# A change to a kernel

A Trainium2 kernel in raw Bass. Each change is traced through the code before it is run; then its result is given, and at the end why.

## The inputs

From the reference program:

~~~python
kernel_name = 'mk_flamingo_gated_d2_seqx_r8_b441f3'
~~~

The reference program's inputs, by name, type and shape:

~~~text
x: float32 [64, 128, 128]
ctx_1024: float32 [64, 77, 128]
mask_Bx1xSxS2_if1: int32 [64, 1, 128, 77]
mask_BxS2_ff1: float32 [64, 77]
g_xattn: float32 [2]
g_ffn: float32 [2]
L0_xattn_Wv: float32 [128, 128]
L0_xattn_Wk: float32 [128, 128]
L0_xattn_Wq: float32 [128, 128]
L0_xattn_Wo: float32 [128, 128]
L0_xattn_bo: float32 [128]
L0_ffn_router_w: float32 [128, 8]
L0_ffn_up_w: float32 [8, 128, 512]
L0_ffn_down_w: float32 [8, 512, 128]
L1_xattn_Wq: float32 [128, 128]
L1_xattn_bq: float32 [128]
L1_xattn_Wk: float32 [128, 128]
L1_xattn_bk: float32 [128]
L1_xattn_Wv: float32 [128, 128]
L1_xattn_bv: float32 [128]
L1_xattn_Wo: float32 [128, 128]
L1_xattn_bo: float32 [128]
L1_ffn_rw1: float32 [128, 512]
L1_ffn_rb1: float32 [512]
L1_ffn_rw2: float32 [512, 8]
L1_ffn_rb2: float32 [8]
L1_ffn_W1: float32 [8, 128, 512]
L1_ffn_b1: float32 [8, 512]
L1_ffn_W2: float32 [8, 512, 128]
L1_ffn_b2: float32 [8, 128]
~~~

## The kernel

This version passes the check below. Parts that the changes do not touch are left out, as marked.

~~~python
from contextlib import ExitStack
import numpy as np
import concourse.bass as bass
from concourse import mybir
F32 = mybir.dt.float32
F16 = mybir.dt.float16
BF16 = mybir.dt.bfloat16
I32 = mybir.dt.int32
ALU = mybir.AluOpType
ACT = mybir.ActivationFunctionType
AX = mybir.AxisListType.X
B, S, D = 64, 128, 128
K2 = 77
H, HD = 16, 8
G = 4
E, HID = 8, 512
C = HID // 128
TB = 4
# ... lines 19 to 24 stand in the diff
EPS = 1e-5
BQ, BK, BV, BO1, BO0, B2, RB2 = 0, 512, 1024, 1152, 1280, 1408, 1408 + E * D
NBIAS = RB2 + E
C_ID, C_NQ, C_NK, C_SEL, C_UP, C_LOW, C_HALF, C_EPS = 0, 128, 129, 130, 133, 197, 261, 265
NCONST = C_EPS + TB
def wait(eng, sem, value):
    if isinstance(value, int) and value <= 0:
        return
    eng.wait_ge(sem, value)
def loaded(i, p):
    return 8 * (i - p) + 16
def flamingo(nc, x, ctx_in, mask0, mask1, gates_in, consts, wq, wk, wv, wo, biases, rw0, up, down, rw1, rw2, b1, rb1, out):
    with ExitStack() as ctx:
        def sb(name, shape, dt):
            return ctx.enter_context(nc.sbuf_tensor(name, shape, dt))
        def sem(name):
            return ctx.enter_context(nc.semaphore(name))
        made = {}
        def shared_sem(name):
            if name not in made:
                made[name] = sem(name)
            return made[name]
        x_all = sb("x_all", [128, B, D], F32)
        cst = sb("cst", [128, NCONST], F32)
        ident_bf = sb("ident_bf", [128, 128], BF16)
        ones_all = sb("ones_all", [128, 128], BF16)
        ones_bf = ones_all[0:3, :]
        tg = sb("tg", [128, 4], F32)
# ... lines 53 to 56 left out
        bias_bf = sb("bias_bf", [3, NBIAS], BF16)
# ... lines 58 to 64 left out
        rw0_hl = sb("rw0_hl", [128, 2, E], F16)
        rw1_hl = sb("rw1_hl", [128, 2, HID], F16)
        rw2_hl = sb("rw2_hl", [128, 2, C, E], F16)
# ... lines 68 to 73 left out
        xn = sb("xn", [128, 2, D], F32)
# ... lines 75 to 79 left out
        v_s = sb("v_s", [K2, 2, H, 32], F32)
        mx = sb("mx", [128, H], F32)
        sd = sb("sd", [128, 4, G, K2], F32)
        NP, NPT = H * K2, H * 128
        shared = sb("shared", [128, max(NP + NPT, 2 * C * TOK)], F32)
        p_s = shared[:, 0:NP].rearrange("q (j g k) -> q j g k", j=4, g=G)
        pt_s = shared[0:K2, NP:NP + NPT].rearrange("k (j g q) -> k j g q", j=4, g=G)
# ... lines 87 to 93 stand in the diff
        h32 = sb("h32", [128, C, TOK], F32)
        h_hl = shared[:, 0:2 * C * TOK].bitcast(F16).rearrange("p (a t c n) -> p a t c n", a=2, t=2, c=C)
        lg = sb("lg", [128, TB, E], F32)
        cmp_a = sb("cmp_a", [128, TB, E, E], F32)
        cmp_b = sb("cmp_b", [128, TB, E, E], F32)
        rank = sb("rank", [128, TB, E], F32)
        lmax = sb("lmax", [128, TB], F32)
        lsum = sb("lsum", [128, TB], F32)
        gate = sb("gate", [128, B, E], F32)
        ps_s = ctx.enter_context(nc.psum_tensor("ps_s", [128, 4, 512], F32))
        ps_a = ctx.enter_context(nc.psum_tensor("ps_a", [128, 512], F32))
        ps_b = ctx.enter_context(nc.psum_tensor("ps_b", [128, 512], F32))
        ps_6 = ctx.enter_context(nc.psum_tensor("ps_6", [128, 512], F32))
        ps_7 = ctx.enter_context(nc.psum_tensor("ps_7", [128, 512], F32))
        ident = cst[:, C_ID:C_ID + 128]
# ... lines 109 to 112 left out
        progs = {k: [] for k in ("sp", "act", "dve", "pool", "pe")}
        def setup_sp(sp):
            sp.dma_start(cst[:, :], consts).then_inc(m["setup_ld"], 16)
            sp.dma_start(tg[:, :], gates_in.partition_broadcast(128)).then_inc(m["setup_ld"], 16)
# ... lines 117 to 130 left out
        rb1_f = small_w[:, o:o + C]
# ... lines 132 to 149 left out
        def setup_dve(dve):
# ... lines 151 to 157 left out
            nc.vector.tensor_scalar(wq_s[:, :, :, :], wq_s[:, :, :, :], float(INV), None, ALU.mult).then_inc(m["const_ok"], 1)
# ... lines 159 to 180 left out
            sp.wait_ge(m["const_ok"], NCONST_OK)
            for k in range(3):
                sp.dma_start(pen1[k:k + 1, :, :], pen_parts[:, k, :]).then_inc(m["pen_moved"], 16)
        def attention(layer):
            o = layer * B
            n = ("x_ld0", "x_ld1", "ctx_ld0", "ctx_ld1", "mask_ld0", "mask_ld1", "pen", "st1", "st2", "st3", "st4", "xn", "xct", "xct_ev", "q", "q_hi", "q_st",
                 "kv", "v_ev", "k_hi", "k_st", "s", "mx", "sd", "p", "pt0", "pt1", "pt2", "pt3", "pe0", "pe1", "pe2", "pe3",
# ... lines 188 to 195 stand in the diff
                    sp.dma_start(x_all[:, bass.ds(i - o, 1), :], x[bass.ds(i - o, 1), :, :].rearrange("b s d -> s b d")).then_inc(s[f"x_ld{p}"], 16)
                wait(sp, s["xct"], xct_of(i - 2))
                sp.dma_start(ctx_s[:, p, :], ctx_in[bass.ds(i - o, 1), :, :].rearrange("b s d -> s (b d)")).then_inc(s[f"ctx_ld{p}"], 16)
                if layer == 0:
                    wait(sp, s["pen"], i - 1)
                    sp.dma_start(mask_s[:, p, :], mask0[bass.ds(i - o, 1), 0, :, :].rearrange("b s k -> s (b k)")).then_inc(s[f"mask_ld{p}"], 16)
            def sp_prog(sp):
# ... lines 203 to 209 stand in the diff
                    pen_sp(sp)
                with sp.Fori(o + 2, o + B - 1, 2) as i:
                    load(sp, i, 0)
                    load(sp, i + 1, 1)
            def pool_batch(pool, i, p):
                if layer == 0:
                    wait(pool, s[f"mask_ld{p}"], loaded(i, p))
                    wait(pool, s["s"], i - 1)
                wait(pool, s["st2"], i + 1)
                nc.gpsimd.tensor_tensor(rstd[:, p, :], mv[:, p, 1:2], cst[:, C_EPS:C_EPS + 1], ALU.add).then_inc(s["st3"], 1)
                if layer == 0:
# ... lines 221 to 234 stand in the diff
                pe.wait_ge(s[f"ctx_ld{p}"], loaded(i, p))
                nc.tensor.transpose(ps_7[:, 128:256], xn[:, p, :], ident)
                return nc.tensor.transpose(ps_7[:, 256:256 + K2], ctx_s[:, p, :], ident[0:K2, 0:K2])
            def prob_transposes(j, sem_):
                ps = (ps_a, ps_b)[j % 2]
# ... lines 240 to 249 stand in the diff
                        o_ = ps_6[:, g * 128:(g + 1) * 128]
                        mm = nc.tensor.matmul(o_, wq_s[:, layer, g, :], xc_t[:, p, 128:256], start=True, stop=layer == 0)
                        if layer:
                            mm = nc.tensor.matmul(o_, bias_bf[:, BQ + g * 128:BQ + (g + 1) * 128], ones_bf[:, :], start=False, stop=True)
                    mm.then_inc(s["q"], 1)
                if tail:
                    pe.wait_ge(s["pe2"], t + 1)
                    pe.wait_ge(s["pe3"], t + 1)
                    for g in range(G):
                        for j in range(4):
# ... lines 260 to 266 stand in the diff
                        nc.tensor.matmul(o_, wk_s[:, layer, g, :], xc_t[:, p, 256:256 + K2], start=True, stop=layer == 0)
                        if layer:
                            nc.tensor.matmul(o_, bias_bf[:, BK + g * 128:BK + (g + 1) * 128], ones_bf[:, 0:K2], start=False, stop=True)
                    o_ = ps_6[0:K2, G * K2:G * K2 + 128]
                    mm = nc.tensor.matmul(o_, xc_t[:, p, 256:256 + K2], wv_s[:, layer, :], start=True, stop=layer == 0)
                    if layer:
                        mm = nc.tensor.matmul(o_, ones_bf[:, 0:K2], bias_bf[:, BV:BV + 128], start=False, stop=True)
                    mm.then_inc(s["kv"], 1)
                if tail:
                    pe.wait_ge(s["u_ev"], t + 1)
                    wait(pe, s["x_new"], t)
                    for g in range(G):
                        mm = nc.tensor.transpose(ps_7[:, g * 128:(g + 1) * 128], u_s[:, g, :], ident)
                    mm.then_inc(s["ut"], 1)
                if mid:
                    pe.wait_ge(s["p"], k + 1)
# ... lines 283 to 302 stand in the diff
                            nc.tensor.matmul(o_, ident_bf[:, :], pen0[:, p:p + 1, :].broadcast_to([128, G, K2]), start=True, stop=True)
                        else:
                            nc.tensor.matmul(o_, ones_all[:, :], pen1[:, bass.ds(i - o, 1), :].broadcast_to([128, G, K2]), start=True, stop=True)
                    for g in range(G):
                        for j in range(4):
                            r = 32 * j
                            mm = nc.tensor.matmul(ps_s[:, j, g * K2:(g + 1) * K2], q_st[r:r + 32, g, :], k_st[r:r + 32, g, :],
                                                  start=False, stop=True, skip_group_check=True)
                    mm.then_inc(s["s"], 1)
                if tail:
                    pe.wait_ge(s["xct_ev"], xct_of(i + 1))
                    nc.tensor.matmul(ps_7[:, 0:128], xc_t[:, q, 0:128], wo_s[:, layer, :], start=True, stop=False)
                    bo = BO1 if layer else BO0
                    nc.tensor.matmul(ps_7[:, 0:128], ones_bf[:, :], bias_bf[:, bo:bo + 128], start=False, stop=True).then_inc(s["o"], 1)
                if mid:
# ... lines 318 to 333 stand in the diff
                    pe.wait_ge(m["const_ok"], NCONST_OK)
# ... lines 335 to 368 stand in the diff
                    nc.scalar.activation(pt_s[:, j, :, :].rearrange("k g q -> k (g q)"), ps[0:K2, :], ACT.Copy).then_inc(s[f"pe{j}"], 1)
# ... lines 370 to 388 stand in the diff
                if layer == 0:
                    wait(dve, s[f"x_ld{p}"], loaded(i, p))
                wait(dve, s["xn"], i - 1)
                nc.vector.bn_stats(stats[:, p, :], xb).then_inc(s["st1"], 1)
            def norm_aggregate(p):
                nc.vector.bn_aggr(mv[:, p, :], stats[:, p, :]).then_inc(s["st2"], 1)
            def normalise(dve, i, p, n):
                wait(dve, s["st1"], n)
                wait(dve, s["st4"], i + 1)
# ... lines 398 to 420 stand in the diff
                    nc.vector.reciprocal(rden[:, :], ut[:, :, HD]).then_inc(s["rden"], 1)
# ... lines 422 to 453 stand in the diff
            progs["pe"].append(pe_prog)
            progs["act"].append(act_prog)
# ... lines 456 to 592 stand in the diff
        def experts(layer):
            o = layer * NBLK
            n = ("w_ld", "w_hi", "w_lo", "up", "h_ev", "h_hi", "h_lo", "y", "x_new")
            s = {k: shared_sem("f_" + k) for k in n}
            ups = [shared_sem(f"f_up{c}") for c in range(C)]
# ... lines 598 to 607 stand in the diff
            def split_weights(act, dve):
                for k, dst in enumerate((up_hl[:, :, :, :], down_hl[:, :, :, :, :].rearrange("p t e c d -> p t e (c d)"))):
                    if act is not None:
                        act.wait_ge(s["w_ld"], 16 * (2 * layer + k + 1))
                        nc.scalar.activation(dst[:, 0], stage[:, :, :], ACT.Copy).then_inc(s["w_hi"], 1)
                    else:
                        dve.wait_ge(s["w_hi"], 2 * layer + k + 1)
                        nc.vector.tensor_tensor(dst[:, 1], stage[:, :, :], dst[:, 0], ALU.subtract).then_inc(s["w_lo"], 1)
            def pe_prog(pe):
                pe.wait_ge(m["phase_end"], base)
                pe.wait_ge(s["w_lo"], 2 * layer + 2)
                def up_products(i, e, u):
                    for c in range(C):
                        wait(pe, evs[c], u)
                        for k, (a, w) in enumerate(((0, 0), (1, 0), (0, 1))):
                            mm = nc.tensor.matmul(ps_s[:, c, :], up_hl[:, w, e, c * 128:(c + 1) * 128],
                                                  xt_hl[:, a, bass.ds((i - o) * TOK, TOK)], start=k == 0, stop=k == 2)
                        mm.then_inc(ups[c], 1)
                def down_products(e, u):
                    ps = (ps_a, ps_b)[e % 2]
                    pe.wait_ge(los[C - 1], u + 1)
                    wait(pe, s["x_new"], u - 1)
# ... lines 630 to 658 left out
            def act_prog(act):
                act.wait_ge(m["phase_end"], base)
                split_weights(act, None)
                with act.Fori(o, o + NBLK) as i:
                    for e in range(E):
                        u = i * E + e
                        for c in range(C):
                            act.wait_ge(ups[c], u + 1)
                            act.wait_ge(los[c], u)
                            if layer:
                                nc.scalar.activation(h32[:, c, :], ps_s[:, c, :], ACT.Relu, bias=b1_f[:, e, c:c + 1]).then_inc(evs[c], 1)
                            else:
                                nc.scalar.activation(h32[:, c, :], ps_s[:, c, :], ACT.Gelu_apprx_tanh).then_inc(evs[c], 1)
                phase_end(act)
            def pool_prog(pool):
                pool.wait_ge(m["phase_end"], base)
                phase_end(pool)
            def dve_prog(dve):
                dve.wait_ge(m["phase_end"], base)
                split_weights(None, dve)
                def hidden(e, u):
                    for c in range(C):
                        dve.wait_ge(evs[c], u + 1)
                        if c == 0:
                            wait(dve, s["y"], u - 1)
                        nc.vector.tensor_copy(h_hl[:, e % 2, 0, c, :], h32[:, c, :]).then_inc(his[c], 1)
                        dve.wait_ge(his[c], u + 1)
                        nc.vector.tensor_tensor(h_hl[:, e % 2, 1, c, :], h32[:, c, :], h_hl[:, e % 2, 0, c, :], ALU.subtract).then_inc(los[c], 1)
                def residual(i, e, u):
                    ps = (ps_a, ps_b)[e % 2]
                    dve.wait_ge(s["y"], u + 1)
                    wait(dve, s["x_new"], u)
                    for b in range(TB):
                        xb = x_all[:, bass.ds((i - o) * TB + b, 1), :].rearrange("s b d -> s (b d)")
                        gb = gate[:, bass.ds((i - o) * TB + b, 1), e:e + 1].rearrange("s b e -> s (b e)")
                        ins = nc.vector.scalar_tensor_tensor(xb, ps[:, b * 128:(b + 1) * 128], gb, xb, ALU.mult, ALU.add)
                    ins.then_inc(s["x_new"], 1)
                hidden(0, o * E)
                for e in range(E):
                    hidden((e + 1) % 2, o * E + e + 1)
                    residual(o, e, o * E + e)
                with dve.Fori(o + 1, o + NBLK - 1) as i:
                    for e in range(E):
                        hidden((e + 1) % 2, i * E + e + 1)
                        residual(i, e, i * E + e)
                i = o + NBLK - 1
                for e in range(E):
                    if e < E - 1:
                        hidden((e + 1) % 2, i * E + e + 1)
                    residual(i, e, i * E + e)
                phase_end(dve)
            progs["sp"].append(sp_prog)
            progs["pool"].append(pool_prog)
            progs["pe"].append(pe_prog)
            progs["act"].append(act_prog)
# ... lines 714 to 723 stand in the diff
        @block.sync
        def _(sp):
            for f in progs["sp"]:
                f(sp)
            store(sp)
        @block.gpsimd
# ... lines 730 to 756 left out
        both = [stack(a[f"L{l}_xattn_{name}"], G).T.reshape(D, G, 128) for l in range(2)]
# ... lines 758 to 760 left out
    bias = np.concatenate([
        stack(a["L1_xattn_bq"], 0), stack(a["L1_xattn_bk"], 0), a["L1_xattn_bv"], a["L1_xattn_bo"], a["L0_xattn_bo"],
        a["L1_ffn_b2"].reshape(-1), a["L1_ffn_rb2"]])
# ... lines 764 to 792 left out
~~~

## The check

Each version is built for the chip and then run in the instruction-level simulator with its race detector on. The run must end, and the outputs must be finite and agree with the reference within bounds. A version can fail by a data race, a semaphore race, a deadlock, NaN or inf, wrong values, a read of memory that it has not written, or a refusal by the build. The simulator fills memory that was never written with NaN and refuses most reads of bytes that still belong to an earlier tile.

## Change 1, to the kernel above

~~~diff
--- before.py
+++ after.py
@@ -19,6 +19,7 @@
 NBLK = B // TB
 TOK = TB * S
 TOPK = (4, 2)
+FREE = 320
 INV = 1.0 / np.sqrt(np.float32(HD))
 PEN0 = float(-1e20 * INV)
 FMIN = float(np.finfo(np.float32).min)
@@ -87,7 +88,8 @@
         u_s = sb("u_s", [128, G, 128], F32)
         rden = sb("rden", [128, H], F32)
         an = sb("an", [128, H, HD], F32)
-        xn4 = sb("xn4", [128, 2, TB, D], F32)
+        xn4 = sb("xn4", [128, TB, D], F32)
+        hr_hl = sb("hr_hl", [128, 2, C, 128], F16)
         wide = sb("wide", [128, B * S], F32)
         xt_hl = wide[:, :].bitcast(F16).rearrange("p (a n) -> p a n", a=2)
         bias_f = wide[0:3, 0:3 * NBIAS].rearrange("p (a n) -> p a n", a=3)
@@ -188,8 +190,27 @@
                  "u", "u_ev", "ut", "rden", "an", "o", "x_new")
             s = {k: shared_sem("a_" + k) for k in n}
             neg_q, neg_k = cst[:, C_NQ:C_NQ + 1], cst[:, C_NK:C_NK + 1]
+            CHAIN = 3 if layer else 1
+            rn = ("st", "st2", "st3", "st4", "xn", "xt", "hi", "lo", "hid", "h_ev", "h_hi", "h_lo", "l", "lg", "lmax", "sub", "exp",
+                  "cmp", "cmq", "cms", "rank", "sel", "prod", "sum", "rec", "gate")
+            z = {k: shared_sem("r_" + k) for k in rn}
+            OR = layer * NBLK
             def xct_of(i):
                 return i + 1 + 3 * layer
+            def on(i):
+                return not isinstance(i, int) or o <= i < o + B
+            def block_on(r):
+                return not isinstance(r, int) or OR <= r < OR + NBLK
+            def steps(eng, f):
+                for r in (0, 1):
+                    for b in range(TB):
+                        f(eng, OR + r, b)
+                with eng.Fori(OR + 2, OR + NBLK - 1) as r:
+                    for b in range(TB):
+                        f(eng, r, b)
+                for r in (NBLK - 1, NBLK, NBLK + 1):
+                    for b in range(TB):
+                        f(eng, OR + r, b)
             def load(sp, i, p):
                 if layer == 0:
                     wait(sp, s["st1"], i - 1)
@@ -203,7 +224,7 @@
                 if layer == 0:
                     setup_sp(sp)
                 else:
-                    sp.wait_ge(m["phase_end"], 3 * 4)
+                    sp.wait_ge(m["phase_end"], 2 * 4)
                 load(sp, o, 0)
                 load(sp, o + 1, 1)
                 if layer == 0:
@@ -221,14 +242,22 @@
                     nc.gpsimd.tensor_scalar(pen0[:, p, :], mask_s[:, p, :], 0, PEN0, ALU.is_equal, ALU.mult).then_inc(s["pen"], 1)
                 wait(pool, s["st3"], i + 1)
                 nc.gpsimd.tensor_tensor(rstd[:, p, :], rstd[:, p, :], cst[:, C_HALF:C_HALF + 1], ALU.pow).then_inc(s["st4"], 1)
+            def pool_step(pool, r, b):
+                i = r * TB + b
+                if b == 2 and block_on(r - 1):
+                    R = r - 1
+                    pool.wait_ge(z["st2"], R + 1)
+                    nc.gpsimd.tensor_tensor(rs4[:, :, 0], mv4[:, :, 1], cst[:, C_EPS:C_EPS + TB], ALU.add).then_inc(z["st3"], 1)
+                    pool.wait_ge(z["st3"], R + 1)
+                    nc.gpsimd.tensor_tensor(rs4[:, :, 0], rs4[:, :, 0], cst[:, C_HALF:C_HALF + TB], ALU.pow).then_inc(z["st4"], 1)
+                if on(i + 2):
+                    pool_batch(pool, i + 2, b % 2)
             def pool_prog(pool):
                 if layer == 0:
                     setup_pool(pool)
                 pool_batch(pool, o, 0)
                 pool_batch(pool, o + 1, 1)
-                with pool.Fori(o + 2, o + B - 1, 2) as i:
-                    pool_batch(pool, i, 0)
-                    pool_batch(pool, i + 1, 1)
+                steps(pool, pool_step)
                 phase_end(pool)
             def next_transposes(pe, i, p):
                 pe.wait_ge(s["xn"], i + 1)
@@ -240,10 +269,44 @@
                 for g in range(G):
                     mm = nc.tensor.transpose(ps[0:K2, g * 128:(g + 1) * 128], p_s[:, j, g, :], ident)
                 mm.then_inc(sem_, 1)
-            def front(pe, i, p, mid, tail):
+            def token_transposes(pe, R):
+                pe.wait_ge(z["xn"], R + 1)
+                if layer:
+                    wait(pe, z["h_ev"], R * TB - o)
+                for b in range(TB):
+                    mm = nc.tensor.transpose(ps_s[:, b, FREE:FREE + 128], xn4[:, b, :], ident)
+                mm.then_inc(z["xt"], 1)
+            def router_hidden(pe, R, b):
+                if b == 0:
+                    pe.wait_ge(z["hi"], R + 1)
+                    pe.wait_ge(z["lo"], R + 1)
+                else:
+                    pe.wait_ge(z["h_ev"], R * TB - o + b)
+                for c in range(C):
+                    for k, (a, w) in enumerate(((0, 0), (1, 0), (0, 1))):
+                        mm = nc.tensor.matmul(ps_s[:, c, FREE:FREE + 128], rw1_hl[:, w, c * 128:(c + 1) * 128],
+                                              xt_hl[:, a, bass.ds((R - OR) * TOK + b * 128, 128)], start=k == 0, stop=k == 2)
+                mm.then_inc(z["hid"], 1)
+            def router_logits(pe, R, b):
+                o_ = ps_s[:, 0, FREE + 128 + b * E:FREE + 128 + (b + 1) * E]
+                if layer == 0:
+                    for k, (a, w) in enumerate(((0, 0), (0, 1), (1, 0))):
+                        mm = nc.tensor.matmul(o_, xt_hl[:, a, bass.ds((R - OR) * TOK + b * 128, 128)], rw0_hl[:, w, :],
+                                              start=k == 0, stop=k == 2)
+                else:
+                    pe.wait_ge(z["h_lo"], R * TB - o + b + 1)
+                    nc.tensor.matmul(o_, ones_bf[:, :], bias_bf[:, RB2:RB2 + E], start=True, stop=False)
+                    for c in range(C):
+                        for k, (a, w) in enumerate(((0, 0), (0, 1), (1, 0))):
+                            mm = nc.tensor.matmul(o_, hr_hl[:, a, c, :], rw2_hl[:, w, c, :], start=False, stop=c == C - 1 and k == 2)
+                mm.then_inc(z["l"], 1)
+            def pe_step(pe, r, b):
+                i = r * TB + b
+                p = b % 2
                 q = 1 - p
                 k, t = i - 1, i - 2
-                if front_on(i):
+                mid, tail = on(k), on(t)
+                if on(i):
                     pe.wait_ge(s["xct_ev"], xct_of(i))
                     wait(pe, s["k_st"], i)
                     for g in range(G):
@@ -260,7 +323,13 @@
                             mm = nc.tensor.matmul(ps_a[32 * j:32 * j + 32, g * 128:(g + 1) * 128], v_s[:, p, 4 * g + j, :],
                                                   pt_s[:, j, g, :], start=True, stop=True)
                     mm.then_inc(s["u"], 1)
-                if front_on(i):
+                if b == 3 and block_on(r - 1):
+                    wait(pe, s["sd"], min(i, o + B) if isinstance(i, int) else i)
+                    token_transposes(pe, r - 1)
+                if layer and b < 3 and block_on(r - 2):
+                    wait(pe, s["sd"], min(i, o + B) if isinstance(i, int) else i)
+                    router_hidden(pe, r - 2, b + 1)
+                if on(i):
                     pe.wait_ge(s["q_st"], i + 1)
                     for g in range(G):
                         o_ = ps_6[:, g * K2:(g + 1) * K2]
@@ -283,20 +352,42 @@
                     prob_transposes(0, s["pt0"])
                     wait(pe, s["pe3"], k)
                     prob_transposes(1, s["pt1"])
+                if layer and block_on(r - 2):
+                    if b < 3:
+                        pe.wait_ge(z["h_ev"], (r - 2) * TB - o + b + 2)
+                    elif block_on(r - 1):
+                        pe.wait_ge(z["lo"], r)
+                    router_logits(pe, r - 2, b)
+                if layer and b == 3 and block_on(r - 1):
+                    if block_on(r - 2):
+                        pe.wait_ge(z["lg"], r - 1)
+                    router_hidden(pe, r - 1, 0)
+                if not layer and b == 0 and block_on(r - 2):
+                    pe.wait_ge(z["hi"], r - 1)
+                    pe.wait_ge(z["lo"], r - 1)
+                    for b_ in range(TB):
+                        router_logits(pe, r - 2, b_)
                 if tail:
                     pe.wait_ge(s["an"], t + 1)
                     mm = nc.tensor.transpose(ps_7[:, 0:128], an[:, :, :].rearrange("q h d -> q (h d)"), ident)
-                if front_on(i + 1):
+                if on(i + 1):
                     if not tail:
                         pe.wait_ge(s["xct_ev"], xct_of(i))
                     mm = next_transposes(pe, i + 1, q)
-                if tail or front_on(i + 1):
+                if tail or on(i + 1):
                     mm.then_inc(s["xct"], 1)
-                if front_on(i):
+                if on(i):
                     pe.wait_ge(s["k_st"], i + 1)
                     if layer == 0:
                         pe.wait_ge(s["pen"], i + 1)
                     wait(pe, s["sd"], i)
+                    if b == CHAIN and block_on(r - 2):
+                        pe.wait_ge(z["lg"], r - 1)
+                    if b == 3 and block_on(r - 1):
+                        if layer:
+                            pe.wait_ge(z["h_ev"], (r - 1) * TB - o + 1)
+                        else:
+                            pe.wait_ge(z["lo"], r)
                     for j in range(4):
                         o_ = ps_s[:, j, 0:G * K2].rearrange("q (g k) -> q g k", g=G)
                         if layer == 0:
@@ -318,16 +409,6 @@
                     for j in (2, 3):
                         pe.wait_ge(s[f"pe{j - 2}"], k + 1)
                         prob_transposes(j, s[f"pt{j}"])
-            def front_on(i):
-                return not isinstance(i, int) or i < o + B
-            def steps(eng, f):
-                for i in range(4):
-                    f(eng, o + i, i % 2, i > 0, i > 1)
-                with eng.Fori(o + 4, o + B - 3, 2) as i:
-                    f(eng, i, 0, True, True)
-                    f(eng, i + 1, 1, True, True)
-                for i in range(B - 2, B + 2):
-                    f(eng, o + i, i % 2, i < B + 1, True)
             def pe_prog(pe):
                 if layer == 0:
                     pe.wait_ge(m["setup_ld"], NLD)
@@ -335,34 +416,49 @@
                     pe.wait_ge(m["bias_ok"], BIAS_STEPS)
                 else:
                     pe.wait_ge(m["pen_moved"], 48)
-                    pe.wait_ge(m["phase_end"], 3 * 4)
+                    pe.wait_ge(m["phase_end"], 2 * 4)
                 next_transposes(pe, o, 0).then_inc(s["xct"], 1)
-                steps(pe, front)
+                steps(pe, pe_step)
                 phase_end(pe)
             def evacuate_transposes(act, i, p, first, last):
                 act.wait_ge(s["xct"], xct_of(i))
                 nc.scalar.activation(xc_t[:, p, first:last], ps_7[:, first:last], ACT.Copy).then_inc(s["xct_ev"], 1)
-            def act_batch(act, i, p, mid, tail):
+            def router_relu(act, R, b):
+                act.wait_ge(z["hid"], R * TB - o + b + 1)
+                wait(act, z["h_lo"], R * TB - o + b)
+                for c in range(C):
+                    ins = nc.scalar.activation(h32[:, c, 0:128], ps_s[:, c, FREE:FREE + 128], ACT.Relu, bias=rb1_f[:, c:c + 1])
+                ins.then_inc(z["h_ev"], 1)
+            def act_step(act, r, b):
+                i = r * TB + b
+                p = b % 2
                 q = 1 - p
                 k, t = i - 1, i - 2
-                if front_on(i):
+                mid, tail = on(k), on(t)
+                if on(i):
                     act.wait_ge(s["q"], i + 1)
                     wait(act, s["q_st"], i)
                     nc.scalar.activation(q_hi[:, :, :].rearrange("p g q -> p (g q)"), ps_6[:, :], ACT.Copy).then_inc(s["q_hi"], 1)
                 if tail:
                     act.wait_ge(s["u"], t + 1)
                     nc.scalar.activation(u_s[:, :, :].rearrange("p g q -> p (g q)"), ps_a[:, :], ACT.Copy).then_inc(s["u_ev"], 1)
+                if b == 3 and block_on(r - 1):
+                    act.wait_ge(z["xt"], r)
+                    nc.scalar.activation(xt_hl[:, 0, bass.ds((r - 1 - OR) * TOK, TOK)].rearrange("d (b s) -> d b s", b=TB),
+                                         ps_s[:, :, FREE:FREE + 128], ACT.Copy).then_inc(z["hi"], 1)
                 if mid:
                     act.wait_ge(s["sd"], k + 1)
                     wait(act, s["pt3"], k)
                     nc.scalar.activation(p_s[:, :, :, :].rearrange("q j g k -> q (j g k)"), sd[:, :, :, :].rearrange("q j g k -> q (j g k)"),
                                          ACT.Exp).then_inc(s["p"], 1)
-                if front_on(i):
+                if on(i):
                     act.wait_ge(s["kv"], i + 1)
                     nc.scalar.activation(v_s[:, p, :, 0:HD], ps_6[0:K2, G * K2:G * K2 + 128].rearrange("k (h d) -> k h d", h=H),
                                          ACT.Copy).then_inc(s["v_ev"], 1)
                     wait(act, s["k_st"], i)
                     nc.scalar.activation(k_hi[:, :, :].rearrange("p g k -> p (g k)"), ps_6[:, 0:G * K2], ACT.Copy).then_inc(s["k_hi"], 1)
+                if layer and b < 3 and block_on(r - 2):
+                    router_relu(act, r - 2, b + 1)
                 def evacuate(j):
                     act.wait_ge(s[f"pt{j}"], k + 1)
                     ps = (ps_a, ps_b)[j % 2]
@@ -370,19 +466,25 @@
                 if mid:
                     evacuate(0)
                     evacuate(1)
-                if tail or front_on(i + 1):
-                    evacuate_transposes(act, i + 1, q, 0 if tail else 128, 256 + K2 if front_on(i + 1) else 128)
+                if tail or on(i + 1):
+                    evacuate_transposes(act, i + 1, q, 0 if tail else 128, 256 + K2 if on(i + 1) else 128)
+                if layer and b == 3 and block_on(r - 1):
+                    router_relu(act, r - 1, 0)
                 if mid:
                     evacuate(2)
+                if b == CHAIN and block_on(r - 2):
+                    act.wait_ge(z["sub"], r - 1)
+                    nc.scalar.activation(lg[:, :, :], lg[:, :, :], ACT.Exp).then_inc(z["exp"], 1)
+                if mid:
                     evacuate(3)
             def act_prog(act):
                 if layer == 0:
                     setup_act(act)
                     act.wait_ge(m["const_ok"], NCONST_OK)
                 else:
-                    act.wait_ge(m["phase_end"], 3 * 4)
+                    act.wait_ge(m["phase_end"], 2 * 4)
                 evacuate_transposes(act, o, 0, 128, 256 + K2)
-                steps(act, act_batch)
+                steps(act, act_step)
                 phase_end(act)
             def norm_stats(dve, i, p):
                 xb = x_all[:, bass.ds(i - o, 1), :].rearrange("s b d -> s (b d)")
@@ -398,23 +500,86 @@
                 wait(dve, s["xct"], xct_of(i - 2))
                 nc.vector.tensor_scalar(xn[:, p, :], x_all[:, bass.ds(i - o, 1), :].rearrange("s b d -> s (b d)"), mv[:, p, 0:1], rstd[:, p, :],
                                         ALU.subtract, ALU.mult).then_inc(s["xn"], 1)
-            def dve_batch(dve, i, p, mid, tail):
+            def router_pick(dve, R):
+                dve.wait_ge(z["l"], R * TB + TB)
+                nc.vector.tensor_copy(lg[:, :, :].rearrange("p b e -> p (b e)"), ps_s[:, 0, FREE + 128:FREE + 128 + TB * E]).then_inc(z["lg"], 1)
+                dve.wait_ge(z["lg"], R + 1)
+                mine = lg[:, :, :].unsqueeze(3).broadcast_to([128, TB, E, E])
+                other = lg[:, :, :].unsqueeze(2).broadcast_to([128, TB, E, E])
+                for b in range(TB):
+                    nc.vector.tensor_tensor(cmp_a[:, b], other[:, b], mine[:, b], ALU.is_gt)
+                    ins = nc.vector.tensor_tensor(cmp_b[:, b], other[:, b], mine[:, b], ALU.is_equal)
+                ins.then_inc(z["cmp"], 1)
+                nc.vector.tensor_reduce(lmax[:, :], lg[:, :, :], AX, ALU.max).then_inc(z["lmax"], 1)
+                dve.wait_ge(z["lmax"], R + 1)
+                nc.vector.tensor_tensor(lg[:, :, :], lg[:, :, :], lmax[:, :].unsqueeze(2).broadcast_to([128, TB, E]), ALU.subtract).then_inc(z["sub"], 1)
+                dve.wait_ge(z["cmp"], R + 1)
+                low = cst[:, C_LOW:C_LOW + 64].rearrange("p (a b) -> p a b", a=E)
+                for b in range(TB):
+                    ins = nc.vector.tensor_tensor(cmp_b[:, b], cmp_b[:, b], low, ALU.mult)
+                ins.then_inc(z["cmq"], 1)
+                dve.wait_ge(z["cmq"], R + 1)
+                nc.vector.tensor_tensor(cmp_a[:, :, :, :], cmp_a[:, :, :, :], cmp_b[:, :, :, :], ALU.add).then_inc(z["cms"], 1)
+                dve.wait_ge(z["cms"], R + 1)
+                nc.vector.tensor_reduce(rank[:, :, :], cmp_a[:, :, :, :], AX, ALU.add).then_inc(z["rank"], 1)
+                dve.wait_ge(z["rank"], R + 1)
+                nc.vector.tensor_scalar(rank[:, :, :], rank[:, :, :], float(TOPK[layer]), None, ALU.is_lt).then_inc(z["sel"], 1)
+            def router_gates(dve, R):
+                dve.wait_ge(z["sel"], R + 1)
+                dve.wait_ge(z["exp"], R + 1)
+                nc.vector.tensor_tensor(lg[:, :, :], lg[:, :, :], rank[:, :, :], ALU.mult).then_inc(z["prod"], 1)
+                dve.wait_ge(z["prod"], R + 1)
+                nc.vector.tensor_reduce(lsum[:, :], lg[:, :, :], AX, ALU.add).then_inc(z["sum"], 1)
+                dve.wait_ge(z["sum"], R + 1)
+                nc.vector.reciprocal(lsum[:, :], lsum[:, :]).then_inc(z["rec"], 1)
+                dve.wait_ge(z["rec"], R + 1)
+                nc.vector.scalar_tensor_tensor(gate[:, bass.ds((R - OR) * TB, TB), :], lg[:, :, :], tg[:, 2 + layer:3 + layer],
+                                               lsum[:, :].unsqueeze(2).broadcast_to([128, TB, E]), ALU.mult, ALU.mult).then_inc(z["gate"], 1)
+            def router_split(dve, R, b):
+                dve.wait_ge(z["h_ev"], R * TB - o + b + 1)
+                wait(dve, z["l"], R * TB + b)
+                nc.vector.tensor_copy(hr_hl[:, 0], h32[:, :, 0:128]).then_inc(z["h_hi"], 1)
+                dve.wait_ge(z["h_hi"], R * TB - o + b + 1)
+                nc.vector.tensor_tensor(hr_hl[:, 1], h32[:, :, 0:128], hr_hl[:, 0], ALU.subtract).then_inc(z["h_lo"], 1)
+            def token_rows(R, b):
+                return x_all[:, bass.ds((R - OR) * TB + b, 1), :].rearrange("s b d -> s (b d)")
+            def dve_step(dve, r, b):
+                i = r * TB + b
+                p = b % 2
                 q = 1 - p
                 t = i - 2
-                if front_on(i):
+                tail = on(t)
+                if on(i):
                     dve.wait_ge(s["q_hi"], i + 1)
                     nc.vector.scalar_tensor_tensor(q_st[:, :, :].rearrange("p g q -> p (g q)"), q_hi[:, :, :].rearrange("p g q -> p (g q)"), neg_q,
                                                    ps_6[:, :], ALU.mult, ALU.add).then_inc(s["q_st"], 1)
-                if front_on(i + 2):
+                if b == 2 and block_on(r - 1):
+                    dve.wait_ge(s["x_new"], t)
+                    for b_ in range(TB):
+                        ins = nc.vector.bn_stats(st4[:, b_, :], token_rows(r - 1, b_))
+                    ins.then_inc(z["st"], 1)
+                if on(i + 2):
                     norm_stats(dve, i + 2, p)
-                if front_on(i + 1):
-                    normalise(dve, i + 1, q, i + 3 if front_on(i + 2) else 0)
-                if front_on(i + 2):
+                if on(i + 1):
+                    normalise(dve, i + 1, q, i + 3 if on(i + 2) else 0)
+                if on(i + 2):
                     norm_aggregate(p)
-                if front_on(i):
+                if layer and block_on(r - 2):
+                    router_split(dve, r - 2, b)
+                if on(i):
                     dve.wait_ge(s["k_hi"], i + 1)
                     nc.vector.scalar_tensor_tensor(k_st[:, :, :].rearrange("p g k -> p (g k)"), k_hi[:, :, :].rearrange("p g k -> p (g k)"), neg_k,
                                                    ps_6[:, 0:G * K2], ALU.mult, ALU.add).then_inc(s["k_st"], 1)
+                if b == 2 and block_on(r - 1):
+                    dve.wait_ge(z["st"], r)
+                    nc.vector.memset(lmax[:, :], 0.0)
+                    for b_ in range(TB):
+                        ins = nc.vector.bn_aggr(mv4[:, b_, :], st4[:, b_, :])
+                    ins.then_inc(z["st2"], 1)
+                if b == 3 and block_on(r - 1):
+                    dve.wait_ge(z["hi"], r)
+                    xt = xt_hl[:, :, bass.ds((r - 1 - OR) * TOK, TOK)].rearrange("d a (b s) -> d a b s", b=TB)
+                    nc.vector.tensor_tensor(xt[:, 1], ps_s[:, :, FREE:FREE + 128], xt[:, 0], ALU.subtract).then_inc(z["lo"], 1)
                 if tail:
                     dve.wait_ge(s["ut"], t + 1)
                     ut = ps_7[:, :].rearrange("q (h r) -> q h r", r=32)
@@ -422,32 +587,41 @@
                     dve.wait_ge(s["rden"], t + 1)
                     nc.vector.tensor_tensor(an[:, :, :], ut[:, :, 0:HD], rden[:, :].unsqueeze(2).broadcast_to([128, H, HD]),
                                             ALU.mult).then_inc(s["an"], 1)
+                if b == CHAIN and block_on(r - 2):
+                    router_pick(dve, r - 2)
                 sc = ps_s[:, :, 0:G * K2].rearrange("q j (g k) -> q j g k", g=G)
-                if front_on(i):
+                if on(i):
                     dve.wait_ge(s["s"], i + 1)
                     nc.vector.tensor_reduce(mx[:, :].rearrange("q (j g) -> q j g", j=4), sc, AX, ALU.max).then_inc(s["mx"], 1)
                 if tail:
                     dve.wait_ge(s["o"], t + 1)
                     xb = x_all[:, bass.ds(t - o, 1), :].rearrange("s b d -> s (b d)")
                     nc.vector.scalar_tensor_tensor(xb, ps_7[:, 0:128], tg[:, layer:layer + 1], xb, ALU.mult, ALU.add).then_inc(s["x_new"], 1)
-                if front_on(i):
+                if b == 2 and block_on(r - 1):
+                    dve.wait_ge(z["st4"], r)
+                    for b_ in range(TB):
+                        ins = nc.vector.tensor_scalar(xn4[:, b_, :], token_rows(r - 1, b_), mv4[:, b_, 0:1], rs4[:, b_, :], ALU.subtract, ALU.mult)
+                    ins.then_inc(z["xn"], 1)
+                if on(i):
                     dve.wait_ge(s["mx"], i + 1)
                     wait(dve, s["p"], i)
                     nc.vector.tensor_tensor(sd[:, :, :, :], sc, mx[:, :].rearrange("q (j g) -> q j g", j=4).unsqueeze(3).broadcast_to([128, 4, G, K2]),
                                             ALU.subtract).then_inc(s["sd"], 1)
+                if b == CHAIN and block_on(r - 2):
+                    router_gates(dve, r - 2)
             def dve_prog(dve):
                 if layer == 0:
                     setup_dve(dve)
                     dve.wait_ge(m["const_ok"], NCONST_OK)
                 else:
-                    dve.wait_ge(m["phase_end"], 3 * 4)
+                    dve.wait_ge(m["phase_end"], 2 * 4)
                 norm_stats(dve, o, 0)
                 norm_stats(dve, o + 1, 1)
                 dve.wait_ge(s["st1"], o + 2)
                 norm_aggregate(0)
                 norm_aggregate(1)
                 normalise(dve, o, 0, 0)
-                steps(dve, dve_batch)
+                steps(dve, dve_step)
                 phase_end(dve)
             progs["sp"].append(sp_prog)
             progs["pool"].append(pool_prog)
@@ -456,137 +630,6 @@
             progs["dve"].append(dve_prog)
         def phase_end(eng):
             eng.drain().then_inc(m["phase_end"], 1)
-        def router(layer):
-            o = layer * NBLK
-            n = ("st", "st2", "st3", "st4", "xn", "xt", "hi", "lo", "h", "h_ev", "h_hi", "h_lo", "l", "lg", "lmax", "sub", "exp",
-                 "cmp", "cmq", "cms", "cmt", "rank", "sel", "prod", "sum", "rec", "gate")
-            s = {k: shared_sem("r_" + k) for k in n}
-            base = (1 + 3 * layer) * 4 if layer == 0 else 4 * 4
-            def pool_prog(pool):
-                pool.wait_ge(m["phase_end"], base)
-                with pool.Fori(o, o + NBLK) as i:
-                    pool.wait_ge(s["st2"], i + 1)
-                    nc.gpsimd.tensor_tensor(rs4[:, :, 0], mv4[:, :, 1], cst[:, C_EPS:C_EPS + TB], ALU.add).then_inc(s["st3"], 1)
-                    pool.wait_ge(s["st3"], i + 1)
-                    nc.gpsimd.tensor_tensor(rs4[:, :, 0], rs4[:, :, 0], cst[:, C_HALF:C_HALF + TB], ALU.pow).then_inc(s["st4"], 1)
-                phase_end(pool)
-            def pe_prog(pe):
-                pe.wait_ge(m["phase_end"], base)
-                with pe.Fori(o, o + NBLK) as i:
-                    pe.wait_ge(s["xn"], i + 1)
-                    pe.wait_ge(s["lo"], i)
-                    for b in range(TB):
-                        mm = nc.tensor.transpose(ps_6[:, b * 128:(b + 1) * 128], xn4[:, 0, b, :], ident)
-                    mm.then_inc(s["xt"], 1)
-                    pe.wait_ge(s["hi"], i + 1)
-                    pe.wait_ge(s["lo"], i + 1)
-                    if layer == 0:
-                        pe.wait_ge(s["lg"], i)
-                        for b in range(TB):
-                            for k, (a, w) in enumerate(((0, 0), (0, 1), (1, 0))):
-                                mm = nc.tensor.matmul(ps_7[:, b * E:(b + 1) * E], xt_hl[:, a, bass.ds((i - o) * TOK + b * 128, 128)],
-                                                      rw0_hl[:, w, :], start=k == 0, stop=k == 2)
-                        mm.then_inc(s["l"], 1)
-                    else:
-                        pe.wait_ge(s["h_ev"], i - o)
-                        for c in range(C):
-                            for k, (a, w) in enumerate(((0, 0), (1, 0), (0, 1))):
-                                mm = nc.tensor.matmul(ps_s[:, c, :], rw1_hl[:, w, c * 128:(c + 1) * 128],
-                                                      xt_hl[:, a, bass.ds((i - o) * TOK, TOK)], start=k == 0, stop=k == 2)
-                        mm.then_inc(s["h"], 1)
-                        pe.wait_ge(s["h_lo"], i - o + 1)
-                        pe.wait_ge(s["lg"], i)
-                        for b in range(TB):
-                            o_ = ps_7[:, b * E:(b + 1) * E]
-                            nc.tensor.matmul(o_, ones_bf[:, :], bias_bf[:, RB2:RB2 + E], start=True, stop=False)
-                            for c in range(C):
-                                for k, (a, w) in enumerate(((0, 0), (0, 1), (1, 0))):
-                                    mm = nc.tensor.matmul(o_, h_hl[:, 0, a, c, b * 128:(b + 1) * 128], rw2_hl[:, w, c, :],
-                                                          start=False, stop=c == C - 1 and k == 2)
-                        mm.then_inc(s["l"], 1)
-                phase_end(pe)
-            def act_prog(act):
-                act.wait_ge(m["phase_end"], base)
-                with act.Fori(o, o + NBLK) as i:
-                    act.wait_ge(s["xt"], i + 1)
-                    nc.scalar.activation(xt_hl[:, 0, bass.ds((i - o) * TOK, TOK)], ps_6[:, :], ACT.Copy).then_inc(s["hi"], 1)
-                    if layer:
-                        act.wait_ge(s["h"], i - o + 1)
-                        act.wait_ge(s["h_lo"], i - o)
-                        for c in range(C):
-                            ins = nc.scalar.activation(h32[:, c, :], ps_s[:, c, :], ACT.Relu, bias=rb1_f[:, c:c + 1])
-                        ins.then_inc(s["h_ev"], 1)
-                    act.wait_ge(s["sub"], i + 1)
-                    nc.scalar.activation(lg[:, :, :], lg[:, :, :], ACT.Exp).then_inc(s["exp"], 1)
-                phase_end(act)
-            def dve_prog(dve):
-                dve.wait_ge(m["phase_end"], base)
-                up_tri = cst[:, C_UP:C_UP + 64].rearrange("p (a b) -> p a b", a=E).unsqueeze(1).broadcast_to([128, TB, E, E])
-                with dve.Fori(o, o + NBLK) as i:
-                    dve.wait_ge(s["xn"], i)
-                    for b in range(TB):
-                        xb = x_all[:, bass.ds((i - o) * TB + b, 1), :].rearrange("s b d -> s (b d)")
-                        ins = nc.vector.bn_stats(st4[:, b, :], xb)
-                    ins.then_inc(s["st"], 1)
-                    dve.wait_ge(s["st"], i + 1)
-                    nc.vector.memset(lmax[:, :], 0.0)
-                    for b in range(TB):
-                        ins = nc.vector.bn_aggr(mv4[:, b, :], st4[:, b, :])
-                    ins.then_inc(s["st2"], 1)
-                    dve.wait_ge(s["st4"], i + 1)
-                    dve.wait_ge(s["xt"], i)
-                    for b in range(TB):
-                        xb = x_all[:, bass.ds((i - o) * TB + b, 1), :].rearrange("s b d -> s (b d)")
-                        ins = nc.vector.tensor_scalar(xn4[:, 0, b, :], xb, mv4[:, b, 0:1], rs4[:, b, :], ALU.subtract, ALU.mult)
-                    ins.then_inc(s["xn"], 1)
-                    dve.wait_ge(s["hi"], i + 1)
-                    nc.vector.tensor_tensor(xt_hl[:, 1, bass.ds((i - o) * TOK, TOK)], ps_6[:, :], xt_hl[:, 0, bass.ds((i - o) * TOK, TOK)],
-                                            ALU.subtract).then_inc(s["lo"], 1)
-                    if layer:
-                        dve.wait_ge(s["h_ev"], i - o + 1)
-                        dve.wait_ge(s["l"], i)
-                        nc.vector.tensor_copy(h_hl[:, 0, 0], h32[:, :, :]).then_inc(s["h_hi"], 1)
-                        dve.wait_ge(s["h_hi"], i - o + 1)
-                        nc.vector.tensor_tensor(h_hl[:, 0, 1], h32[:, :, :], h_hl[:, 0, 0], ALU.subtract).then_inc(s["h_lo"], 1)
-                    dve.wait_ge(s["l"], i + 1)
-                    dve.wait_ge(s["gate"], i)
-                    nc.vector.tensor_copy(lg[:, :, :].rearrange("p b e -> p (b e)"), ps_7[:, 0:TB * E]).then_inc(s["lg"], 1)
-                    dve.wait_ge(s["lg"], i + 1)
-                    mine = lg[:, :, :].unsqueeze(3).broadcast_to([128, TB, E, E])
-                    other = lg[:, :, :].unsqueeze(2).broadcast_to([128, TB, E, E])
-                    for b in range(TB):
-                        nc.vector.tensor_tensor(cmp_a[:, b], other[:, b], mine[:, b], ALU.is_gt)
-                        ins = nc.vector.tensor_tensor(cmp_b[:, b], other[:, b], mine[:, b], ALU.is_equal)
-                    ins.then_inc(s["cmp"], 1)
-                    nc.vector.tensor_reduce(lmax[:, :], lg[:, :, :], AX, ALU.max).then_inc(s["lmax"], 1)
-                    dve.wait_ge(s["cmp"], i + 1)
-                    low = cst[:, C_LOW:C_LOW + 64].rearrange("p (a b) -> p a b", a=E)
-                    for b in range(TB):
-                        ins = nc.vector.tensor_tensor(cmp_b[:, b], cmp_b[:, b], low, ALU.mult)
-                    ins.then_inc(s["cmq"], 1)
-                    dve.wait_ge(s["cmq"], i + 1)
-                    nc.vector.tensor_tensor(cmp_a[:, :, :, :], cmp_a[:, :, :, :], cmp_b[:, :, :, :], ALU.add).then_inc(s["cms"], 1)
-                    dve.wait_ge(s["cms"], i + 1)
-                    nc.vector.tensor_reduce(rank[:, :, :], cmp_a[:, :, :, :], AX, ALU.add).then_inc(s["rank"], 1)
-                    dve.wait_ge(s["lmax"], i + 1)
-                    nc.vector.tensor_tensor(lg[:, :, :], lg[:, :, :], lmax[:, :].unsqueeze(2).broadcast_to([128, TB, E]), ALU.subtract).then_inc(s["sub"], 1)
-                    dve.wait_ge(s["rank"], i + 1)
-                    nc.vector.tensor_scalar(rank[:, :, :], rank[:, :, :], float(TOPK[layer]), None, ALU.is_lt).then_inc(s["sel"], 1)
-                    dve.wait_ge(s["sel"], i + 1)
-                    dve.wait_ge(s["exp"], i + 1)
-                    nc.vector.tensor_tensor(lg[:, :, :], lg[:, :, :], rank[:, :, :], ALU.mult).then_inc(s["prod"], 1)
-                    dve.wait_ge(s["prod"], i + 1)
-                    nc.vector.tensor_reduce(lsum[:, :], lg[:, :, :], AX, ALU.add).then_inc(s["sum"], 1)
-                    dve.wait_ge(s["sum"], i + 1)
-                    nc.vector.reciprocal(lsum[:, :], lsum[:, :]).then_inc(s["rec"], 1)
-                    dve.wait_ge(s["rec"], i + 1)
-                    nc.vector.scalar_tensor_tensor(gate[:, bass.ds((i - o) * TB, TB), :], lg[:, :, :], tg[:, 2 + layer:3 + layer],
-                                                   lsum[:, :].unsqueeze(2).broadcast_to([128, TB, E]), ALU.mult, ALU.mult).then_inc(s["gate"], 1)
-                phase_end(dve)
-            progs["pool"].append(pool_prog)
-            progs["pe"].append(pe_prog)
-            progs["act"].append(act_prog)
-            progs["dve"].append(dve_prog)
         st4 = sb("st4", [128, TB, 6], F32)
         mv4 = sb("mv4", [128, TB, 2], F32)
         rs4 = sb("rs4", [128, TB, 1], F32)
@@ -598,10 +641,10 @@
             evs = [shared_sem(f"f_ev{c}") for c in range(C)]
             his = [shared_sem(f"f_hi{c}") for c in range(C)]
             los = [shared_sem(f"f_lo{c}") for c in range(C)]
-            base = (2 + 3 * layer) * 4
+            base = (1 + 2 * layer) * 4
             def sp_prog(sp):
                 if layer:
-                    sp.wait_ge(m["phase_end"], 3 * 4)
+                    sp.wait_ge(m["phase_end"], 2 * 4)
                 sp.dma_start(stage[:, :, :], up[layer]).then_inc(s["w_ld"], 16)
                 sp.wait_ge(s["w_lo"], 2 * layer + 1)
                 sp.dma_start(stage[:, :, :], down[layer]).then_inc(s["w_ld"], 16)
@@ -714,10 +757,9 @@
             progs["dve"].append(dve_prog)
         for layer in range(2):
             attention(layer)
-            router(layer)
             experts(layer)
         def store(sp):
-            sp.wait_ge(m["phase_end"], 6 * 4)
+            sp.wait_ge(m["phase_end"], 4 * 4)
             for k in range(8):
                 sp.dma_start(out[k * 8:(k + 1) * 8].rearrange("b s d -> s b d"), x_all[:, k * 8:(k + 1) * 8, :]).then_inc(m["out_st"], 16)
             sp.wait_ge(m["out_st"], 128)
~~~

### Trace

1. The diff, hunk by hunk.
- `FREE = 320`: a column offset in each `ps_s` bank.
- `xn4` loses a dimension; new `hr_hl` [128,2,4,128] F16.
- New semaphores `z`, `CHAIN`, `on`, `block_on`, and `steps` over (r, b), r from OR to OR+17.
- `phase_end` waits go from 12 to 8; experts' `base` becomes 4 and 12; the store waits for 16.
- Pool: `pool_step` carries the `rs4` pair at b=2.
- PE: `token_transposes`, `router_hidden` and `router_logits` write `ps_s` at columns 320 and up; new waits before the scores.
- ACT: the `xt_hl` hi copy, `router_relu`, Exp on `lg`.
- DVE: `router_pick`, `router_gates`, `router_split`, block statistics, `xn4`, the lo subtraction.
- `router` is removed.

2. Counts. Four engines increment `phase_end` per phase: attention 0 gives 4, experts 0 gives 8, attention 1 gives 12, experts 1 gives 16. All new constants agree. Columns: scores 0:308, router 320:448, logits 448:480, all within 512. `xct` per layer: one before the loop, then steps 0 to 65 increment, 67 in all. The first increment of layer 1 gives 68 = `xct_of(64)` = 64+1+3.

3. The runtime loop. `Fori(OR+2, OR+15)` covers r=2 to 14, taking the end as exclusive like the old `Fori(o, o+NBLK)`. There i runs 8 to 59, so i-2 to i+2 lie in range and r-2, r-1 are valid blocks. Static r=15,16,17 finish blocks 14 and 15.

4. Does `wide` alias? `bias_f = wide[0:3, ...]` shares bytes with `xt_hl`, now written from step 7 of attention 0. `pe_prog` waits `m["bias_ok"]` for `BIAS_STEPS` before any PE work, and the hi copy waits `z["xt"]` from PE. The setup lines that use `bias_f` are left out.

5. Block statistics at step (r,2), r=1: t=4, `dve.wait_ge(s["x_new"], t)` needs tokens 0 to 3 updated; token 3 is written at step 5. Met. Same-engine reuse: `st4` is rewritten after DVE waited `z["st4"]`, which follows `z["st2"]`. `mv4` and `rs4` were read by the `xn` operation; `z["xn"]` feeds `xt`, `hi`, and DVE waits `z["hi"]` at b=3. `xn4` is rewritten after that same wait, so PE's read is complete.

6. PSUM banks, layer 0. The Trainium skill's page "PSUM — Partial Sum Buffer" states that two engines in one bank × quadrant collide even on disjoint columns, reads included. Step 7: `wait(pe, s["sd"], 7)` puts the transposes after DVE's read for token 6. ACT copies after `xt`=1, DVE subtracts after `hi`=1, the scores wait `lo`≥1. Step 8: logits into bank 0 wait `hi` and `lo`≥1. Does DVE's `sd` read of token 7 overlap them? `if mid: pe.wait_ge(s["p"], k + 1)` comes earlier, p≥8 follows ACT's wait for sd≥8. Step 9: `router_pick` reads bank 0 after `l`≥4; the scores of step 9 wait `lg`≥1, and the logits of step 12 follow. At r=17, b=0, `mid` is off, but `lo`≥16 comes on DVE after its last reads.

7. PSUM banks, layer 1, OR=16, o=64. Step (17,3): `h_ev`≥0, transposes, then `router_hidden(16,0)` waits `hi`, `lo`≥17; relu gives `h_ev`=1; the scores wait `h_ev`≥1. Step (18,0): `router_hidden(16,1)` after sd and `h_ev`≥1; relu waits `hid`≥2 and `h_lo`≥1; logits wait `h_ev`≥2 and `h_lo`≥1; the scores follow. Step (18,3): transposes for block 17 wait `h_ev`≥4; logits(16,3) wait `lo`≥18; `router_hidden(17,0)` waits `lg`≥17. On DVE the lo subtraction precedes `router_pick`, which needs `l`≥68 = 64+4. No cycle: split(16,0) needs only `h_ev`=1 from the step before, and split(16,1) waits `l`≥65 from step (18,0). At r=33, b=3 the logits have no bank wait, but `h_lo`≥64 follows `h_ev`=64.

8. Written-bits. A `start=True` clears the bits of the whole bank, not data. Each logit group is contiguous on PE; earlier logit columns keep their data. The scores' `start=False` matmuls follow their own `start=True` penalty matmul with no router matmul between. Values hold.

9. `router_pick` was reordered. The subtraction into `lg` now sits here:
`ins.then_inc(z["cmp"], 1)`, `tensor_reduce(lmax...)`, `dve.wait_ge(z["lmax"], R + 1)`, `tensor_tensor(lg, lg, lmax, subtract)`, then `dve.wait_ge(z["cmp"], R + 1)`.
The removed code waited `cmp` before writing `lg`. Is the write ordered after the compares' reads of `lg`? The wait on `lmax` confirms a later DVE instruction is complete. The old code already leaned on that: only the last compare increments `cmp`, and `cms` reads `cmp_a` from the earlier ones. The PSUM page calls the VectorE queue strict FIFO; whether that extends to completion, the Trainium skill does not say. The increment of a later instruction is the only cover.

10. Waits lost with the removed block: `wait xn i`, `wait xt i`, `wait lo i`, `wait gate i`. The first three are covered in steps 5 to 7. `dve.wait_ge(s["gate"], i)` stood right before the copy into `lg`. No wait on `z["gate"]` remains. The gate operation of block R-1 reads `lg` and `lsum` as the last DVE instruction of step (r,CHAIN); the copy into `lg` comes four steps later. Between them DVE waits on its own later increments (`s["mx"]`, `z["st"]`, `s["rden"]`), which cover it in the sense of step 9. ACT's Exp on `lg` waits `sub`, which follows `lg`.

11. The memset of `lmax`. Before, `lmax` was zeroed after `wait st`, with the reading subtraction earlier than the `st` increment. Now in layer 0 the subtraction is at b=1, and the memset at b=2 follows `wait z["st"]`, incremented later than it. Memset to the next reduce: `z["st4"]` wait, resting on `st2` after the memset. In layer 1 the memset at b=2 precedes the reduce at b=3 with the same wait between. Closed both ways.

12. The tail, r=OR+17, where `on` and `tail` are off. Layer 0: the gate operation of block 14 at step 65, then `z["st"]` wait at step 66, then pick at step 69. Covered. Layer 1: gates of block 30 at (32,3); `router_split` at (33,0) waits `h_hi`, a later increment. `hr_hl` is rewritten after `l`; `hr_hl[:,0]` was read by the previous lo operation, and `l` follows `h_lo`. `h32` is rewritten after `h_lo`. Pool's `rs4` pair waits `st2` and `st3`; in `pool_step`, `pool_batch` covers tokens 2 to 63, and its `st2` comes from `norm_aggregate` in the DVE step before the `st4` wait.

13. Space. `xn4` frees 2048 B, `hr_hl` adds 2048 B; the total is unchanged. New PSUM operands are read by ACT and DVE only, one PSUM input each.

14. Weighing. Every cross-engine access to `ps_s` closes on a wait, the counts agree, and no cycle appears. The riskiest new accesses are the subtraction into `lg` before the `cmp` wait, closed by `dve.wait_ge(z["lmax"], R + 1)`, and the layer-0 logits beside DVE's score read, closed by `pe.wait_ge(s["p"], k + 1)`. A race report on the first remains possible. The forecast is a pass.

Verdict before the run: it passes the check (chance of passing: 62 in 100).

### Result

The version passed the check.

## Why change 1 passed

A near version failed with a data race:

~~~text
PsumBankConflict: PSUM bank conflict (core 0): PE WRITE(ps_s) and the earlier DVE READ(ps_s) both use PSUM bank 0, partitions 0-31, and nothing orders them: the earlier instruction is DVE instruction #105 and engine PE is only synchronized with DVE instructions through #104.
Prior Instruction I-1846 : DVE TensorTensor wait:S[a_p]>=6 out=[dt.float32@sd_set:[[1232, 128], [1, 1232]]] in=[dt.float32@ps_s_set:[[2048, 128], [512, 4], [1, 308]], dt.float32@mx_set:[[16, 128], [1, 16], [0, 77]]] op=AluOpType.subtract  update:S[a_sd]++1
[cut]
~~~

From that version to this one:

~~~diff
--- before.py
+++ after.py
@@ -325,6 +325,8 @@
                     mm.then_inc(s["u"], 1)
                 if b == 3 and block_on(r - 1):
+                    wait(pe, s["sd"], min(i, o + B) if isinstance(i, int) else i)
                     token_transposes(pe, r - 1)
                 if layer and b < 3 and block_on(r - 2):
+                    wait(pe, s["sd"], min(i, o + B) if isinstance(i, int) else i)
                     router_hidden(pe, r - 2, b + 1)
                 if on(i):
@@ -352,6 +354,12 @@
                     prob_transposes(1, s["pt1"])
                 if layer and block_on(r - 2):
+                    if b < 3:
+                        pe.wait_ge(z["h_ev"], (r - 2) * TB - o + b + 2)
+                    elif block_on(r - 1):
+                        pe.wait_ge(z["lo"], r)
                     router_logits(pe, r - 2, b)
                 if layer and b == 3 and block_on(r - 1):
+                    if block_on(r - 2):
+                        pe.wait_ge(z["lg"], r - 1)
                     router_hidden(pe, r - 1, 0)
                 if not layer and b == 0 and block_on(r - 2):
@@ -374,4 +382,11 @@
                         pe.wait_ge(s["pen"], i + 1)
                     wait(pe, s["sd"], i)
+                    if b == CHAIN and block_on(r - 2):
+                        pe.wait_ge(z["lg"], r - 1)
+                    if b == 3 and block_on(r - 1):
+                        if layer:
+                            pe.wait_ge(z["h_ev"], (r - 1) * TB - o + 1)
+                        else:
+                            pe.wait_ge(z["lo"], r)
                     for j in range(4):
                         o_ = ps_s[:, j, 0:G * K2].rearrange("q (g k) -> q g k", g=G)
@@ -487,5 +502,5 @@
                                         ALU.subtract, ALU.mult).then_inc(s["xn"], 1)
             def router_pick(dve, R):
-                dve.wait_ge(z["l"], (R - OR) * 4 + 4 + 4 * OR)
+                dve.wait_ge(z["l"], R * TB + TB)
                 nc.vector.tensor_copy(lg[:, :, :].rearrange("p b e -> p (b e)"), ps_s[:, 0, FREE + 128:FREE + 128 + TB * E]).then_inc(z["lg"], 1)
                 dve.wait_ge(z["lg"], R + 1)
~~~

The change moves the router's matmuls into columns 320 to 480 of the four `ps_s` banks, whose columns 0 to 308 hold the scores. The deciding rule comes from the Trainium skill's page "PSUM — Partial Sum Buffer": two engines in one bank × quadrant collide even on disjoint columns. The message applies it by bank and partition range.

The weakest place is step 7 (r=1, b=3), where `token_transposes` first writes `ps_s[:, b, FREE:FREE + 128]`. Its own wait, `pe.wait_ge(z["xn"], R + 1)`, is met by DVE's `xn4` operations of step 6, which stand directly before the subtraction into `sd` that reads the scores. The line `wait(pe, s["sd"], min(i, o + B) if isinstance(i, int) else i)` asks for 7 there and covers that read.

The near version lacked this line. Its message names I-1846, the subtraction with `wait:S[a_p]>=6`, so token 6, whose increment brings `a_sd` to 7. PE was synchronized through #104 and the read is #105, which fits `xn` being the instruction before. The PE write is not printed, but the code fixes it: in step 7 the transposes are the only PE writes to `ps_s` before the scores' own `wait(pe, s["sd"], i)`, and the first of them writes bank 0. The same wait before `router_hidden` guards layer 1; a version lacking only that one is not run.

The trace in hindsight. Step 6 decided it: `wait(pe, s["sd"], 7)` before the transposes is the line the near version lacked, though step 14 ranked other accesses as riskier. Step 3 is false in "finish blocks 14 and 15": r=15 also runs the pick and gates of block 13, so 13, 14 and 15. The other counts recompute correctly. The doubts of steps 9 and 10 about `lg` are settled for the simulator, which accepts a wait on a later DVE increment; they stay open for the chip. Step 4 rested on left-out setup lines, and step 3 inferred the exclusive end of `Fori` from the old loop.

To carry over. When a change puts new matmuls or transposes into unused columns of a PSUM bank × quadrant that ACT or DVE already reads, check that PE is ordered after the last such reader of each of these engines, for example by a wait on its increment or on that of a compute instruction that follows it, not only after the producer of its own input.
